# A change to a kernel

A Trainium2 kernel in raw Bass for eight cores. Each change is traced through the code before it is run; then its result is given, and at the end why.

## The inputs

From the reference program:

~~~python
kernel_name = 'mk_hybrid_d1_jaxref_1024_0c121e'
~~~

The reference program's inputs, by name, type and shape, before any split over the cores:

~~~text
L0_attn_a_x: float32 [8, 4096, 1024]
L0_attn_a_Wq: float32 [2048, 1024]
L0_attn_a_Wkv_down: float32 [64, 1024]
L0_attn_a_Wk_up: float32 [2048, 64]
L0_attn_a_Wv_up: float32 [2048, 64]
L0_attn_a_Wo: float32 [1024, 2048]
L0_attn_b_W_A: float32 [1024, 1024]
L0_attn_b_W_B: float32 [1024, 1024]
L0_attn_b_W_C: float32 [1024, 1024]
L0_ffn_signatures_raw: float32 [64, 1024]
L0_ffn_knot_values: float32 [8]
L0_ffn_temperature: float32 [1]
L0_ffn_compress_w1: float32 [1024, 256]
L0_ffn_compress_b1: float32 [256]
L0_ffn_compress_w2: float32 [256, 2]
L0_ffn_compress_b2: float32 [2]
L0_ffn_spline_w1: float32 [64, 2, 16]
L0_ffn_spline_b1: float32 [64, 16]
L0_ffn_spline_w2: float32 [64, 16, 1]
L0_ffn_spline_b2: float32 [64, 1]
L0_ffn_directions: float32 [64, 1024]
L0_ffn_norm_gamma: float32 [1024]
L0_ffn_norm_beta: float32 [1024]
L0_ffn_output_scale: float32 [1]
~~~

## The kernel

This version passes the check below. Parts that the changes do not touch are left out, as marked.

~~~python
import numpy as np
from contextlib import ExitStack
import concourse.bass as bass
import concourse.mybir as mybir
from concourse.bass_utils import run_bass_kernel_spmd
F32 = mybir.dt.float32
BF16 = mybir.dt.bfloat16
AF = mybir.ActivationFunctionType
ALU = mybir.AluOpType
AX = mybir.AxisListType
T = 4096
D = 1024
# ... lines 13 to 15 left out
SEMS = (
    "ar_ld at_e at_oc at_ov at_pv at_s bd_g bd_p bd_r bd_v cn_g cp_p cp_v cst_pool cst_sp ct_ld "
    "cw_ld cw_p di_ld di_p fb_p fb_v gb_ld ge_a h0_g isq_v ks_ld0 ks_ld1 ks_ld2 ks_ld3 ks_ld4 ks_p "
# ... lines 19 to 26 left out
def build_nc():
    nc = bass.Bass("TRN2", target_bir_lowering=False)
    I = {}
    def inp(name, shape, dt=F32):
        I[name] = nc.dram_tensor(name, shape, dt, kind="ExternalInput").ap()
# ... lines 32 to 44 left out
    xout = nc.dram_tensor("xout", [T, D], F32, kind="ExternalOutput").ap()
    xres = nc.dram_tensor("xres", [T, D], F32, kind="Internal").ap()
    def dscr(name, shape, dt):
        return nc.dram_tensor(name, shape, dt, kind="Internal").ap()
# ... lines 49 to 53 left out
    with ExitStack() as stack:
# ... lines 55 to 73 left out
        isg2 = isig[:, 6:7]
        isg4 = isig[:, 7:8]
        uf = [sbt(f"uf{w}", [128, 8]) for w in range(3)]
        spv = sbt("spv", [128, 16])
        negC = sbt("negC", [128, 32])
        lmx = sbt("lmx", [128, 16])
        epsv = sbt("epsv", [128, 1])
        halfv = sbt("halfv", [128, 32])
        mhalfv = sbt("mhalfv", [128, 2])
        onesq = sbt("onesq", [128, 128])
        indab = sbt("indab", [128, 256], BF16)
        bn6 = sbt("bn6", [128, 48])
        mvb = sbt("mvb", [128, 64])
        mvv = mvb.rearrange("p (i s) -> p i s", s=2)
        rsd = sbt("rsd", [128, 32])
        nbs = sbt("nbs", [128, 32])
        s1A, ssA, m2A, veA, rsA, nbA = [sbt(f"lnA{i}", [128, 2]) for i in range(6)]
        s1B, ssB, m2B, veB, rsB, muB = [sbt(f"lnB{i}", [128, 2]) for i in range(6)]
        s1C, ssC, m2C, veC, rsC, nbC = [sbt(f"lnC{i}", [128, 2]) for i in range(6)]
        cps = sbt("cps", [128, 4])
        cpt = sbt("cpt", [128, 4])
        tcl = sbt("tcl", [128, 16])
        tcc = sbt("tcc", [128, 16])
        sga = isig[:, 4:5]
        sba = isig[:, 5:6]
        gts = sbt("gts", [128, 16])
        eqs = sbt("eqs", [128, 16])
        ohc = sbt("ohc", [128, 16])
        ohl = sbt("ohl", [128, 16])
        mxs = sbt("mxs", [128, 4])
        pcs = sbt("pcs", [128, 128])
        prd = sbt("prd", [128, 128])
        oh_b = sbt("oh_b", [128, 128], BF16)
        ohT = sbt("ohT", [64, 256], BF16)
        hm1 = sbt("hm1", [128, 32])
        hm2 = sbt("hm2", [128, 32])
        mgs = sbt("mgs", [128, 4])
        mag = sbt("mag", [128, 2])
        BIG1 = sbt("BIG1", [128, 32768], BF16)
        BIG2 = sbt("BIG2", [128, 32768], BF16)
        WA = sbt("WA", [128, 16384], BF16)
        SCR = sbt("SCR", [128, 6144])
        SCB = sbt("SCB", [128, 8192], BF16)
        psA = pst("psA", [128, 2048])
        psB = pst("psB", [128, 2048])
        psA_b = psA.bitcast(BF16)
        psB_b = psB.bitcast(BF16)
        S = {n: stack.enter_context(nc.semaphore(n)) for n in SEMS}
        def f8(ap):
            return ap.rearrange("p (f n) -> p f n", f=8)
        def dram8(ap):
            return ap.rearrange("(c p) n -> p c n", p=128)
        xn = BIG1[:, 0:8 * T]
# ... lines 127 to 132 stand in the diff
            for dst, src in (
                (onesr_f[:], I["onesr"]), (w8_f[:], I["w8"]), (cj_t[:], I["cj"]),
                (cb1_c[:], I["cb1c"]), (cb2_t[:], I["cb2"]),
                (srow[0:1, 0:8], I["knots"]), (srow[0:1, 8:9], I["temp"]),
                (srow[0:1, 9:10], I["osc"]), (SUF[0:64, 3072:4096], I["sraw"]),
            ):
                y.dma_start(out=dst, in_=src).then_inc(S["cst_sp"], 16)
        def pool_setup_loads(g):
            g.dma_start(out=idn_b[:], in_=I["idn"]).then_inc(S["cst_pool"], 16)
            g.dma_start(out=spl_b[:], in_=I["spl"]).then_inc(S["cst_pool"], 16)
            g.dma_start(out=cw2_b[:].rearrange("p (c n) -> p c n", c=2),
                        in_=I["cw2"].rearrange("(c p) n -> p c n", p=128)).then_inc(S["cst_pool"], 16)
            g.dma_start(out=SUB[0:64, 2048:2056], in_=I["ind8"]).then_inc(S["cst_pool"], 16)
        def pool_setup(g):
            g.memset(epsv[:], 1e-5).then_inc(S["cn_g"], 1)
            g.memset(halfv[:], 0.5).then_inc(S["cn_g"], 1)
# ... lines 149 to 162 stand in the diff
            g.tensor_copy(SUB[64:72, 0:D], SUF[0:8, 2048:3072]).then_inc(S["set_g"], 1)
            g.wait_ge(S["set_g"], 2)
        def dve_setup(v):
            sv = S["set_v"]
            v.wait_ge(S["cst_sp"], 16 * N_CST_SP)
            v.tensor_tensor(srow[0:1, 16:23], srow[0:1, 1:8], srow[0:1, 0:7], ALU.subtract).then_inc(sv, 1)
            v.tensor_scalar_add(srow[0:1, 26:27], srow[0:1, 8:9], 1e-6).then_inc(sv, 1)
            v.wait_ge(sv, 2)
            v.reciprocal(srow[0:1, 24:25], srow[0:1, 26:27]).then_inc(sv, 1)
            v.tensor_copy(srow[0:1, 23:24], srow[0:1, 0:1]).then_inc(sv, 1)
            v.tensor_copy(srow[0:1, 25:26], srow[0:1, 9:10]).then_inc(sv, 1)
            v.wait_ge(S["set_p"], 1)
            v.tensor_copy(dkn[:, 0:8], psB[:, 1536:1544]).then_inc(sv, 1)
            v.tensor_copy(itemp[:], psB[:, 1544:1545]).then_inc(sv, 1)
            v.tensor_copy(oscb[:], psB[:, 1545:1546]).then_inc(sv, 1)
            v.wait_ge(sv, 7)
            v.tensor_scalar_mul(thsc[:], itemp[:], 0.5).then_inc(sv, 1)
            sraw = SUF[0:64, 3072:4096]
            v.tensor_single_scalar(SUF[0:64, 0:D], sraw, 0.3, ALU.is_gt).then_inc(sv, 1)
            v.tensor_single_scalar(SUF[0:64, 1024:2048], sraw, -0.3, ALU.is_lt).then_inc(sv, 1)
            v.wait_ge(sv, 11)
            v.tensor_tensor(SUF[0:64, 2048:3072], SUF[0:64, 0:D], SUF[0:64, 1024:2048],
                            ALU.subtract).then_inc(sv, 1)
            v.wait_ge(sv, 12)
            v.wait_ge(S["set_p"], 2)
            v.tensor_single_scalar(SUF[0:8, 0:D], psB[0:8, 0:1024], 0.0, ALU.is_gt).then_inc(sv, 1)
            v.tensor_single_scalar(SUF[0:8, 1024:2048], psB[0:8, 0:1024], 0.0, ALU.is_lt).then_inc(sv, 1)
            v.wait_ge(sv, 14)
            v.tensor_tensor(SUF[0:8, 2048:3072], SUF[0:8, 0:D], SUF[0:8, 1024:2048],
                            ALU.subtract).then_inc(sv, 1)
            for fc in range(8):
                v.wait_ge(S["set_p"], 3 + fc)
                v.tensor_copy(sigsT[:, fc * 72:(fc + 1) * 72], psB_b[:, 3072:3144]).then_inc(sv, 1)
        def pe_setup(t):
            t.wait_ge(S["set_v"], 5)
            t.matmul(psB[:, 1536:1546], onesr_f[:], srow[0:1, 16:26], start=True, stop=True).then_inc(S["set_p"], 1)
            t.wait_ge(S["set_g"], 1)
            t.wait_ge(S["cst_pool"], 16 * N_CST_POOL)
            for n in range(2):
                ins = t.matmul(psB[0:8, n * 512:(n + 1) * 512], SUB[0:64, 2048:2056],
                               SUB[0:64, n * 512:(n + 1) * 512], start=True, stop=True)
            ins.then_inc(S["set_p"], 1)
            t.wait_ge(S["set_g"], 2)
            t.wait_ge(S["set_v"], 15)
            for fc in range(8):
                if fc:
                    t.wait_ge(S["set_v"], 15 + fc)
                t.transpose(psB_b[:, 3072:3136], SUB[0:64, fc * 128:(fc + 1) * 128], idn_b[0:64, 0:64])
                t.transpose(psB_b[:, 3136:3144], SUB[64:72, fc * 128:(fc + 1) * 128],
                            idn_b[64:72, 64:72]).then_inc(S["set_p"], 1)
        NT = T // 128
        NXB = 5
        PROJ = {6: 0, 7: 1, 8: 2, 9: 3, 10: 4, 12: 5, 14: 6, 16: 7}
        WQ_STEP = {2: (0, 1), 3: (2, 3), 4: (4, 5), 5: (6, 7)}
        qTp = BIG2[:, 0:4 * T]
# ... lines 218 to 225 stand in the diff
        wvn = WA[:, 15360:16384]
        wkn = BIG2[:, 14336:15360]
        sqb = SCR.bitcast(BF16)[:, 10240:11264]
        def XT(i):
            return SCR[:, (i % NXB) * 1024:(i % NXB + 1) * 1024]
        def XNT(i):
            return SCB[:, (i % 4) * 1024:(i % 4 + 1) * 1024]
        def TP(i):
            return psA_b[:, (i % 2) * 1024:(i % 2 + 1) * 1024]
        def pr_bank(g):
            return psA[:, 1024 + (g % 2) * 512:1536 + (g % 2) * 512]
        def pr_dst(nb, c):
            if c == 0:
                return latT[:, nb * 512:(nb + 1) * 512]
            return qTp[:, (4 * nb + c - 1) * 512:(4 * nb + c) * 512]
        def sp_front(y):
            for i in range(NT):
                if i >= NXB:
                    y.wait_ge(S["l1_ap"], i - NXB + 1)
                y.dma_start(out=XT(i), in_=I["x"][i * 128:(i + 1) * 128, :]).then_inc(S[f"xn_ld{i % NXB}"], 16)
        def pool_front_loads(g):
            g.dma_start(out=wkn.rearrange("p (c n) -> p c n", c=16),
                        in_=I["wku"].rearrange("(c p) n -> p c n", p=128)).then_inc(S["wk_ld"], 16)
            for q in range(4):
                g.dma_start(out=WQN[:, q * 4096:(q + 1) * 4096].rearrange("p (c n) -> p c n", c=4),
                            in_=I["wq"].rearrange("(c p) n -> p c n", p=128)[:, q * 4:(q + 1) * 4, :]
                            ).then_inc(S[f"wq_ld{q}"], 16)
            for d in range(2):
                g.dma_start(out=WQPv[:, :, 512 + d * 64:576 + d * 64],
                            in_=dram8(I["wkvT"])).then_inc(S["kv_ld"], 16)
            g.dma_start(out=wvn.rearrange("p (c n) -> p c n", c=16),
                        in_=I["wvu"].rearrange("(c p) n -> p c n", p=128)).then_inc(S["wv_ld"], 16)
        def pool_front(g):
            g.wait_ge(S["wq_p"], 8)
            g.dma_start(out=WQN.rearrange("p (c n) -> p c n", c=16),
                        in_=I["woT"].rearrange("(c p) n -> p c n", p=128)).then_inc(S["wo_w"], 16)
            for nb in range(8):
                for c in range(5):
                    n = 5 * nb + c
                    if c in (0, 2, 4):
                        g.wait_ge(S["pr_v"], 3 * nb + c // 2 + 1)
                    else:
                        g.wait_ge(S["pr_a"], 2 * nb + (c + 1) // 2)
                    if n >= 2:
                        g.wait_ge(S["bd_p"], n - 1)
                    sl = pr_dst(nb, c)
                    g.tensor_tensor(sqb[:, (n % 2) * 512:(n % 2 + 1) * 512], sl, sl, ALU.mult).then_inc(S["bd_g"], 1)
            g.wait_ge(S["pr_p"], 40)
            g.memset(ub[0], 0.03125).then_inc(S["sp_i"], 1)
            g.memset(ub[1], 0.03125).then_inc(S["sp_i"], 1)
            g.dma_start(out=f8(WN[0]), in_=dram8(I["wa"])).then_inc(S["sn_ld0"], 16)
            g.dma_start(out=f8(WN[1]), in_=dram8(I["waT"])).then_inc(S["t1_ld"], 16)
            g.dma_start(out=f8(WN[2]), in_=dram8(I["wb"])).then_inc(S["sn_ld1"], 16)
            g.wait_ge(S["fb_p"], 8)
# ... lines 280 to 292 left out
        def dve_nbias(v, j):
            v.wait_ge(S["l1_r"], 2 * j + 2)
            v.scalar_tensor_tensor(nbs[:, 2 * j:2 * j + 2], mvv[:, 2 * j:2 * j + 2, 0], -1.0,
                                   rsd[:, 2 * j:2 * j + 2], ALU.mult, ALU.mult).then_inc(S["l1_nb"], 1)
# ... lines 297 to 320 left out
                    ins = t.transpose(TP(i)[:, fc * 128:(fc + 1) * 128], XNT(i)[:, fc * 128:(fc + 1) * 128], idn_b[:])
                ins.then_inc(S["l1_tp"], 1)
        def pe_wqp(t, h):
            if h == 0:
                t.wait_ge(S["wk_ld"], 16)
                t.wait_ge(S["set_v"], 23)
            if h % 2 == 0:
                t.wait_ge(S[f"wq_ld{h // 2}"], 16)
            if h:
                t.wait_ge(S["wq_a"], h)
            for mc in range(8):
                for dc in range(2):
                    c = 2 * h + dc
                    ins = t.matmul(psB[:, 1536 + mc * 64:1600 + mc * 64],
                                   WQN[:, c * 1024 + mc * 128:c * 1024 + (mc + 1) * 128],
                                   wkn[:, c * 64:(c + 1) * 64], start=(dc == 0), stop=(dc == 1))
            ins.then_inc(S["wq_p"], 1)
        def act_wqp(s, h):
            s.wait_ge(S["wq_p"], h + 1)
            s.copy(WQPv[:, :, h * 64:(h + 1) * 64],
                   psB[:, 1536:2048].rearrange("p (c m) -> p c m", c=8)).then_inc(S["wq_a"], 1)
        def wait_pr_free(e, g):
            nb, c = divmod(g, 5)
            if c in (0, 2, 4):
                e.wait_ge(S["pr_v"], 3 * nb + c // 2 + 1)
            else:
                e.wait_ge(S["pr_a"], 2 * nb + (c + 1) // 2)
        def pe_proj(t, nb):
            if nb == 0:
                t.wait_ge(S["wq_a"], 8)
                t.wait_ge(S["kv_ld"], 32)
                t.wait_ge(S["set_v"], 23)
            t.wait_ge(S["l1_te"], 4 * nb + 4)
            for c in range(5):
                g = 5 * nb + c
                m0 = 512 if c == 0 else (c - 1) * 128
                if g >= 2:
                    wait_pr_free(t, g - 2)
                for kc in range(8):
                    ins = t.matmul(pr_bank(g), WQP[:, kc * 640 + m0:kc * 640 + m0 + 128],
                                   xn[:, kc * T + nb * 512:kc * T + (nb + 1) * 512],
                                   start=(kc == 0), stop=(kc == 7))
                ins.then_inc(S["pr_p"], 1)
                if c == 1:
                    t.wait_ge(S["pr_v"], 3 * nb + 1)
                    if nb:
                        t.wait_ge(S["lt_v"], nb)
                    for k in range(4):
                        o = nb * 512 + k * 128
                        ins = t.transpose(psB_b[:, 2048 + k * 64:2112 + k * 64], latT[0:64, o:o + 128], idn_b[0:64, 0:64])
                    ins.then_inc(S["lt_p"], 1)
                if c >= 2:
                    pe_bound(t, 5 * nb + c - 2)
            pe_bound(t, 5 * nb + 3)
# ... lines 375 to 381 stand in the diff
            for a in range(1 if n % 5 == 0 else 2):
                ins = t.matmul(psB[:, a * 512:(a + 1) * 512], indab[:, a * 128:(a + 1) * 128],
                               sqb[:, (n % 2) * 512:(n % 2 + 1) * 512], start=True, stop=True)
            ins.then_inc(S["bd_p"], 1)
        def dve_bound(v, n):
            nb, c = divmod(n, 5)
            v.wait_ge(S["bd_p"], n + 1)
            if c == 0:
                v.reduce_max(lmx[:, nb:nb + 1], psB[:, 0:512], axis=AX.X).then_inc(S["bd_v"], 1)
            else:
                v.reduce_max(negC[:, nb * 4 + c - 1:nb * 4 + c], psB[:, 0:1024], axis=AX.X).then_inc(S["bd_v"], 1)
        def dve_pev(v, nb, c):
            g = 5 * nb + c
            v.wait_ge(S["pr_p"], g + 1)
            v.tensor_copy(pr_dst(nb, c), pr_bank(g)).then_inc(S["pr_v"], 1)
        def dve_proj(v, nb):
# ... lines 398 to 405 stand in the diff
            dve_bound(v, 5 * nb + 1)
            dve_pev(v, nb, 4)
            for c in range(2, 5):
                dve_bound(v, 5 * nb + c)
        def act_proj(s, nb):
            for c in (1, 3):
                g = 5 * nb + c
                s.wait_ge(S["pr_p"], g + 1)
                s.copy(pr_dst(nb, c), pr_bank(g)).then_inc(S["pr_a"], 1)
        def pe_front(t):
            for j in range(17):
                if j < 16:
                    pe_tr(t, j)
                for h in WQ_STEP.get(j, ()):
                    pe_wqp(t, h)
                if j in PROJ:
                    pe_proj(t, PROJ[j])
        def dve_front(v):
            for j in range(18):
                if j < 16:
                    dve_stats(v, j)
                if 1 <= j < 17:
                    dve_nbias(v, j - 1)
                if j - 1 in PROJ:
                    dve_proj(v, PROJ[j - 1])
            v.wait_ge(S["bd_v"], 40)
            v.reduce_max(lmx[:, 8:9], lmx[:, 0:8], axis=AX.X).then_inc(S["bd_v"], 1)
            v.wait_ge(S["bd_v"], 41)
            v.tensor_scalar(negC[:], negC[:], lmx[:, 8:9], None, ALU.mult).then_inc(S["bd_v"], 1)
# ... lines 435 to 441 stand in the diff
                if 1 <= j < 17:
                    act_apply(s, j - 1)
                if j >= 2:
                    act_tev(s, j - 2)
                for h in WQ_STEP.get(j - 2, ()):
                    act_wqp(s, h)
                if j - 1 in PROJ:
                    act_proj(s, PROJ[j - 1])
        NKT = T // 128
# ... lines 451 to 457 stand in the diff
        VB = BIG1[:, 28672:29696]
        JK = [BIG1[:, 29696:30720], WA[:, 10240:11264]]
        ub = [BIG1[:, 30720:31744], BIG1[:, 31744:32768], WA[:, 15360:16384]]
        OC = SCR[:, 4096:5120]
        ORC = SCR[:, 5120:6144]
        FB = psB[:, 1024:2048]
        FB_b = psB_b[:, 2048:4096]
        SLOTS_SP = [(k, w) for w in range(3) for k in range(NIT)]
        NSLOT = len(SLOTS_SP)
        A_AT, A_STEP = 20, 22
        SIG_AT = 254
        BC_AT = [264 + 31 * k for k in range(NIT)] + [626 + 30 * k for k in range(NIT)]
        XP = [WN[0], WN[1], SCR.bitcast(BF16)[:, 0:8192], SCB[:, 0:8192]]
        NLEV = 8
        NUNIT = 24 * NLEV - 8
        POW_ST = {3: m16_d, 4: m32_d, 5: m64_d, 6: m128_d, 7: m256_d}
        def item_tiles(kind, a):
            if kind in "gn":
                return 1
            return 2 if kind == "v" or (kind == "u" and a % 24 >= 16) else 4
        def items():
            out = [(1 + 2 * g, "v", g, 0) for g in range(8)]
            free, u, bc, g1 = 17, 0, 0, False
            def put(n, kind, a, h=0):
                out.append((n, kind, a, h))
                return n + item_tiles(kind, a)
            sums = 0
# ... lines 485 to 491 stand in the diff
                    free = put(put(n, "s", k, 0), "s", k, 1)
                elif n < SIG_AT:
                    if u < 24 and n >= A_AT + A_STEP and (n + 4 - A_AT) // A_STEP == k:
                        free = put(n, "u", u)
                        u += 1
                    else:
                        free = n + 1
                elif not g1:
                    free = put(n, "g", 0)
                    g1 = True
                    free += 6
                elif bc < 2 * NIT and n >= BC_AT[bc]:
                    free = put(put(n, "s", NIT + bc, 0), "s", NIT + bc, 1)
                    bc += 1
                elif bc == NIT and ("g", 1) not in [(i[1], i[2]) for i in out] and n >= BC_AT[NIT - 1] + 16:
                    free = put(n, "g", 1)
                elif u < NUNIT:
                    if u % 24 == 0 and free == out[-1][0] + item_tiles(*out[-1][1:3]) and out[-1][1] == "u":
                        n += 2
                    free = put(n, "u", u)
# ... lines 512 to 518 stand in the diff
        X_OF = {i[1:]: x for x, i in enumerate(IT)}
        XU_LAST = X_OF["u", NUNIT - 1, 0]
        IT_OF = {i[0]: x for x, i in enumerate(IT)}
        E_OF = {i[0] + item_tiles(i[1], i[2]) + 1: x for x, i in enumerate(IT) if i[1] != "n"}
        V_AT = [IT[X_OF["s", i, 1]][0] + 5 for i in range(NSLOT)]
# ... lines 524 to 530 stand in the diff
        def lev_out(l):
            return (XP[2], XP[3]) if l % 2 == 0 else (XP[0], XP[1])
        def fb(x):
            return FB[:, (x % 2) * 512:(x % 2 + 1) * 512]
        def pe_item(t, x, q):
            kind, a, h = IT[x][1:]
            if q == 0 and x >= 2:
                t.wait_ge(S["fb_v"], x - 1)
            if kind == "v":
                hp, n = divmod(a, 2)
                hd, dc = divmod(q, 2)
                c = 2 * (2 * hp + hd) + dc
                if x == 0 and q == 0:
                    t.wait_ge(S["wo_w"], 16)
                    t.wait_ge(S["wv_ld"], 16)
                ins = t.matmul(fb(x)[hd * 64:(hd + 1) * 64, :], wvn[:, c * 64:(c + 1) * 64],
                               WQN[:, c * 1024 + n * 512:c * 1024 + (n + 1) * 512], start=(dc == 0), stop=(dc == 1))
                last = q == 3
            elif kind == "s":
                k, w = SLOTS_SP[a]
                if q == 0 and h == 0:
                    if k == 0:
                        t.wait_ge(S[f"sn_ld{w}"], 16)
                        t.wait_ge(S["sp_i"], w + 1)
                    else:
                        t.wait_ge(S[f"sp_u{w}"], k)
                ins = t.matmul(fb(x), ub[w][:, q * 128:(q + 1) * 128], WSP[w][:, q * 1024 + h * 512:q * 1024 + (h + 1) * 512],
                               start=(q == 0), stop=(q == 7))
                last = q == 7
# ... lines 560 to 565 stand in the diff
                if q == 0:
                    if a == 0:
                        t.wait_ge(S["t1_ld"], 16)
                    elif r == 0:
                        t.wait_ge(S["fb_v"], X_OF["u", a - 1, 0] + 1)
                if r < 16:
                    hh, mc = divmod(r, 8)
                    nat, tr = lev_in(l)
                    ins = t.matmul(fb(x), nat[:, q * 1024 + mc * 128:q * 1024 + (mc + 1) * 128],
                                   tr[:, q * 1024 + hh * 512:q * 1024 + (hh + 1) * 512], start=(q == 0), stop=(q == 7))
                else:
                    b = r - 16
                    ins = t.transpose(FB_b[:, (x % 2) * 1024 + q * 128:(x % 2) * 1024 + (q + 1) * 128],
                                      lev_out(l)[1][:, q * 1024 + b * 128:q * 1024 + (b + 1) * 128], idn_b[:])
                last = q == 7
            if last:
                ins.then_inc(S["fb_p"], 1)
            return last
        def pe_attn(t):
            t.wait_ge(S["pr_v"], 24)
            t.wait_ge(S["pr_a"], 16)
            t.wait_ge(S["lt_v"], 8)
            t.wait_ge(S["l1_te"], 32)
            def emit_QK(n):
                s, kt = divmod(n, NKT)
                if n >= 2:
                    t.wait_ge(S["at_e"], n - 1)
                for a in range(2):
                    ins = t.matmul(psA[:, (n % 2) * 1024 + a * 512:(n % 2) * 1024 + (a + 1) * 512],
                                   latT[a * 64:(a + 1) * 64, kt * 128:(kt + 1) * 128],
                                   qTp[a * 64:(a + 1) * 64, s * 512:(s + 1) * 512], start=True, stop=True)
                ins.then_inc(S["at_s"], 1)
            def emit_PV(n):
                s, kt = divmod(n, NKT)
                t.wait_ge(S["at_e"], n + 1)
# ... lines 601 to 609 stand in the diff
            for n in range(NTL + 12):
                if n + 2 < NTL:
                    emit_QK(n + 2)
                if n in IT_OF:
                    x, q = IT_OF[n], 0
                if x is not None:
                    for _ in range(4 if IT[x][1] == "u" and IT[x][2] % 24 >= 16 else 2):
                        if x is not None and pe_item(t, x, q):
                            x = None
                        q += 1
                if n < NTL:
                    emit_PV(n)
        def act_attn(s):
            s.wait_ge(S["bd_v"], 42)
            s.activation(negC[:], negC[:], AF.Ln, bias=epsv[:]).then_inc(S["bd_r"], 1)
            s.wait_ge(S["bd_r"], 1)
            s.activation(negC[:], negC[:], AF.Exp, scale=0.5).then_inc(S["bd_r"], 1)
            s.wait_ge(S["bd_v"], 43)
            s.wait_ge(S["pr_p"], 40)
# ... lines 629 to 635 stand in the diff
            for i in range(NSLOT):
                k, w = SLOTS_SP[i]
                if k < NIT - 1:
                    g.wait_ge(S["sp_j"], jn(i) + 1)
                    g.tensor_tensor(spv[:, 8 + w:9 + w], spv[:, w:w + 1], mhalfv[:, 0:1], ALU.pow).then_inc(S["sp_rn"], 1)
                else:
                    if w == 1:
                        g.wait_ge(S["fb_p"], X_OF["s", i, 1] + 1)
                        g.wait_ge(S["sp_j"], jn(i))
                        g.dma_start(out=f8(WN[2]), in_=dram8(I["wc"])).then_inc(S["sn_ld2"], 16)
                    if w < 2:
                        g.wait_ge(S["fb_v"], X_OF["g", w, 0] + 1)
                        g.tensor_tensor(isig[:, w:w + 1], isig[:, w:w + 1], halfv[:, 0:1], ALU.pow).then_inc(S["sg_g"], 1)
            g.wait_ge(S["at_pv"], 16 * NKT)
            g.dma_start(out=f8(WBT), in_=dram8(I["wbT"])).then_inc(S["wb_ld"], 16)
            g.wait_ge(S["sp_j"], jn(NSLOT))
            g.dma_start(out=dirs_b, in_=I["dirs"]).then_inc(S["di_ld"], 16)
        def jn(n):
            return sum(9 if k < NIT - 1 else 1 for k, w in SLOTS_SP[:n])
        def rn_count(n):
            return sum(1 for k, w in SLOTS_SP[:n + 1] if k < NIT - 1)
        def dve_out(v, s):
            v.wait_ge(S["at_pv"], NKT * (s + 1))
            if s:
# ... lines 660 to 676 stand in the diff
            if kind == "v":
                v.tensor_copy(WVO[:, a * 512:(a + 1) * 512], fb(x)).then_inc(S["fb_v"], 1)
            elif kind == "s":
                w = SLOTS_SP[a][1]
                if a:
                    v.wait_ge(S["sp_j"], jn(a))
                v.tensor_copy(VB[:, h * 512:(h + 1) * 512], fb(x)).then_inc(S["fb_v"], 1)
                if h:
                    v.wait_ge(S["fb_v"], x + 1)
                    v.scalar_tensor_tensor(JK[jn(a) % 2], VB, 1.0, VB, ALU.mult, ALU.mult,
                                           accum_out=spv[:, w:w + 1]).then_inc(S["sp_j"], 1)
            elif kind == "g":
                v.wait_ge(S["sp_j"], jn(NIT * (a + 1)))
                v.reciprocal(spv[:, 12 + a:13 + a], spv[:, a:a + 1]).then_inc(S["sg_v"], 1)
                v.wait_ge(S["sg_v"], a + 1)
                v.tensor_tensor(isig[:, a:a + 1], fb(x)[:, 0:1], spv[:, 12 + a:13 + a], ALU.mult).then_inc(S["fb_v"], 1)
            else:
                l, r = divmod(a, 24)
                if r == 0 and l >= 5:
                    v.wait_ge(S["pw_st"], 16 * (l - 4))
                if r < 16:
                    hh, mc = divmod(r, 8)
                    dst = lev_out(l)[1][:, mc * 1024 + hh * 512:mc * 1024 + (hh + 1) * 512]
                    if l == 1:
                        if r == 0:
                            v.wait_ge(S["isq_v"], 2)
                        v.tensor_scalar(dst, fb(x), isg4, None, ALU.mult).then_inc(S["fb_v"], 1)
                    else:
                        v.tensor_copy(dst, fb(x)).then_inc(S["fb_v"], 1)
                else:
                    b = r - 16
                    v.tensor_copy(lev_out(l)[0][:, b * 1024:(b + 1) * 1024],
                                  FB_b[:, (x % 2) * 1024:(x % 2 + 1) * 1024]).then_inc(S["fb_v"], 1)
        def dve_spec_dot(v, i, c):
            k, w = SLOTS_SP[i]
            q = jn(i) + 1 + c
            v.wait_ge(S["sp_j"], q - 1)
            v.scalar_tensor_tensor(JK[q % 2], WSP[w][:, c * 1024:(c + 1) * 1024], 1.0, VB, ALU.mult, ALU.mult,
                                   accum_out=uf[w][:, c:c + 1]).then_inc(S["sp_j"], 1)
        def dve_spec_u(v, i):
            k, w = SLOTS_SP[i]
            if k < NIT - 1:
                v.wait_ge(S["sp_j"], jn(i + 1))
                v.wait_ge(S["sp_rn"], rn_count(i))
                v.tensor_scalar(ub[w].rearrange("p (c m) -> p c m", c=8),
                                uf[w][:, 0:8].unsqueeze(2).to_broadcast([128, 8, 128]),
                                spv[:, 8 + w:9 + w], None, ALU.mult).then_inc(S[f"sp_u{w}"], 1)
            else:
                v.wait_ge(S[f"sp_u{w}"], NIT - 1)
                ubv = ub[w].rearrange("p (c m) -> p c m", c=8)[:, :, 0]
                v.scalar_tensor_tensor(uf[w][:, 0:8], ubv, 1.0, ubv, ALU.mult, ALU.mult,
                                       accum_out=spv[:, 4 + w:5 + w]).then_inc(S["sp_uu"], 1)
        def dve_scales(v, w):
            iv = S["isq_v"]
            v.wait_ge(S["sg_g"], w + 1)
            if w == 0:
                v.tensor_tensor(isg2, isig[:, 0:1], isig[:, 0:1], ALU.mult).then_inc(iv, 1)
                v.wait_ge(iv, 1)
                v.tensor_tensor(isg4, isg2, isg2, ALU.mult).then_inc(iv, 1)
                v.reciprocal(sga, isig[:, 0:1]).then_inc(iv, 1)
            else:
                v.wait_ge(iv, 3)
                v.tensor_tensor(sba, sga, isig[:, 1:2], ALU.mult).then_inc(iv, 1)
        def dve_attn(v):
            for n in range(NTL + 24):
                if n and n % NKT == 0 and n <= NTL:
                    dve_out(v, n // NKT - 1)
                if n in E_OF:
                    dve_item(v, E_OF[n])
                if n in N_OF:
                    dve_norm(v, *N_OF[n])
# ... lines 748 to 753 left out
        def sp_attn(y):
            for k, l in enumerate(sorted(POW_ST)):
                y.wait_ge(S["fb_v"], X_OF["u", 24 * l + 15, 0] + 1)
# ... lines 757 to 759 left out
        def pe_sigma_c(t):
            t.wait_ge(S["sp_uu"], 3)
            t.wait_ge(S["fb_v"], NX)
            t.matmul(FB[:, 0:1], onesq[:], spv[:, 6:7], start=True, stop=True).then_inc(S["sp_us"], 1)
        def dve_sigma_c(v):
            v.wait_ge(S["sp_us"], 1)
            v.wait_ge(S["sp_j"], jn(NSLOT))
            v.reciprocal(spv[:, 14:15], spv[:, 2:3]).then_inc(S["sg_v"], 1)
            v.wait_ge(S["sg_v"], 3)
            v.tensor_tensor(isig[:, 2:3], FB[:, 0:1], spv[:, 14:15], ALU.mult).then_inc(S["sg_v"], 1)
# ... lines 770 to 785 left out
        XNB = WA[:, 0:4096]
        xnT = WA[:, 4096:6144]
        X3N = WA[:, 6144:8192]
        cw1_b = WA[:, 8192:10240]
        dirs_b = WA[0:64, 10240:11264]
        hsb = [WA[:, 11264:13312], WA[:, 13312:15360]]
        hge = WA[:, 15360:15872]
# ... lines 793 to 797 left out
        R_d = WA[:, 0:8192]
        CT = R_b
        Y = psA[:, 0:1024]
        TB = [psA_b[:, 2048:3072], psB_b[:, 1024:2048]]
        CWB = psA[:, 1536:2048]
        MI = psB[:, 0:512]
        MI_b = psB_b[:, 0:1024]
        SB = [psB[:, 1024:1536], psB[:, 1536:2048]]
# ... lines 806 to 810 left out
        def rs_sem(q, t, kind):
            return S[f"rs_{kind}{(2 * q + t) % SLOTS}"]
# ... lines 813 to 822 left out
        def sp_tail(y, app):
# ... lines 824 to 838 left out
            if app == 0:
                y.wait_ge(S["pw_st"], 80)
                y.wait_ge(S["fb_p"], XU_LAST + 1)
                y.dma_start(out=gam_t, in_=I["gam"]).then_inc(S["gb_ld"], 16)
                y.wait_ge(S["at_ov"], NOV * NST)
# ... lines 844 to 900 left out
        def pe_dirs(t, app, g, a):
# ... lines 902 to 904 left out
            elif g + 1 < NG:
# ... lines 906 to 912 left out
        def pe_tr2(t, app, g):
            q = app * NG + g
            for a in range(2):
# ... lines 916 to 918 left out
                elif app == 1 and g == 0:
# ... lines 920 to 925 left out
        def square_places():
            out = {}
            for app in range(2):
                for k in range(-2, NG + 2):
                    for kind, g, a in (("c", k - 1, 0), ("c", k - 1, 1), ("a", k + 1, 0), ("a", k + 1, 1),
                                       ("b", k, 0), ("b", k, 1)):
                        if 0 <= g < NG and not (kind == "c" and app == 1):
                            out[kind, app * NG + g, a] = len(out)
            return out
        SQ_AT = square_places()
        def act_sq(s, kind, q, a, src, acc):
            n = SQ_AT[kind, q, a]
# ... lines 938 to 1000 left out
        def dve_ln(v, sem, n, s1, ss, m2, ve):
            v.tensor_tensor(m2[:], s1[:], s1[:], ALU.mult).then_inc(S[sem], 1)
            v.wait_ge(S[sem], n + 1)
            v.scalar_tensor_tensor(ve[:], ss[:], float(D), m2[:], ALU.mult, ALU.subtract).then_inc(S[sem], 1)
            v.wait_ge(S[sem], n + 2)
            v.tensor_scalar(ve[:], ve[:], 1.0 / (D * D), 1e-5, ALU.mult, ALU.add).then_inc(S[sem], 1)
        def dve_x2(v, app, g, a):
# ... lines 1008 to 1013 left out
            v.scalar_tensor_tensor(rs_tile(q, a), Y, scale, rs_tile(q, a), ALU.mult, ALU.add,
# ... lines 1015 to 1022 left out
        def dve_nba(v, app, g):
            q = app * NG + g
            v.wait_ge(S["la_g"], q + 1)
            v.scalar_tensor_tensor(nbA[:], s1A[:], -1.0 / D, rsA[:], ALU.mult, ALU.mult).then_inc(S["la_v"], 1)
# ... lines 1027 to 1039 left out
        def dve_calib(v, n, src, dst):
            rv = S["rt_v"]
            u = pcs.rearrange("p (s j) -> p s j", j=8)
            v.scalar_tensor_tensor(u, src.unsqueeze(2).to_broadcast([128, 16, 8]), 3.5,
                                   cj_t[:].unsqueeze(1).to_broadcast([128, 16, 8]), ALU.mult, ALU.add).then_inc(rv, 1)
# ... lines 1045 to 1047 left out
            v.tensor_tensor(u, u, dkn[:].unsqueeze(1).to_broadcast([128, 16, 8]), ALU.mult).then_inc(rv, 1)
            v.wait_ge(rv, n + 3)
            v.reduce_sum(dst, u, axis=AX.X).then_inc(rv, 1)
        def dve_first(v, n, src, dst):
# ... lines 1052 to 1060 left out
            v.tensor_tensor(e3, e3, w8_f[:].unsqueeze(1).to_broadcast([128, 2, 8]), ALU.mult).then_inc(rv, 1)
# ... lines 1062 to 1074 left out
        def dve_route2(v, app, g):
# ... lines 1076 to 1080 left out
            for a in range(2):
                o4 = ohc[:, a * 8:(a + 1) * 8].unsqueeze(2).to_broadcast([128, 8, 8])
                ins = v.tensor_tensor(prd[:, a * 64:(a + 1) * 64].rearrange("p (c l) -> p c l", c=8),
                                      th3[:, a, :].rearrange("p (c l) -> p c l", c=8), o4, ALU.mult)
# ... lines 1085 to 1092 left out
        def dve_onehot(v, app, g):
# ... lines 1094 to 1096 left out
            for a in range(2):
                ins = v.tensor_tensor(oh_b[:, a * 64:(a + 1) * 64].rearrange("p (c l) -> p c l", c=8),
                                      ohc[:, a * 8:(a + 1) * 8].unsqueeze(2).to_broadcast([128, 8, 8]),
                                      ohl[:, a * 8:(a + 1) * 8].unsqueeze(1).to_broadcast([128, 8, 8]), ALU.mult)
# ... lines 1101 to 1107 left out
        def dve_mag(v, app, g):
# ... lines 1109 to 1119 left out
            v.tensor_tensor(h1, pr[:, :, 0:16], c3[:, :, 0:1].to_broadcast([128, 2, 16]), ALU.mult).then_inc(mv, 1)
            v.tensor_tensor(h2, pr[:, :, 16:32], c3[:, :, 1:2].to_broadcast([128, 2, 16]), ALU.mult).then_inc(mv, 1)
# ... lines 1122 to 1126 left out
            v.scalar_tensor_tensor(h2, h1, 0.0, pr[:, :, 48:64], ALU.max, ALU.mult).then_inc(mv, 1)
# ... lines 1128 to 1132 left out
            v.tensor_scalar(mag[:], mgs[:, 2:4], oscb[:], None, ALU.mult).then_inc(mv, 1)
        def dve_y(v, app, g, a):
# ... lines 1135 to 1141 left out
            v.scalar_tensor_tensor(xnt(q, a), Y, mag[:, a:a + 1], xnt(q, a), ALU.mult, ALU.add,
                                   accum_out=s1B[:, a:a + 1]).then_inc(S["y_v"], 1)
        def dve_lnb(v, app, g):
# ... lines 1145 to 1150 left out
            v.tensor_scalar(muB[:], s1B[:], 1.0 / D, None, ALU.mult).then_inc(S["lb_v"], 1)
        def dve_z(v, app, g, a):
# ... lines 1153 to 1159 left out
            v.scalar_tensor_tensor(tz, xnt(q, a), muB[:, a:a + 1], gam_t, ALU.subtract, ALU.mult).then_inc(S["z_v"], 1)
# ... lines 1161 to 1163 left out
            v.scalar_tensor_tensor(rs_tile(q, a), tz, rsB[:, a:a + 1], rs_tile(q, a), ALU.mult, ALU.add,
                                   accum_out=s1C[:, a:a + 1]).then_inc(S["z_v"], 1)
        def pe_wo(t, g, a):
            if g == 0 and a == 0:
                t.wait_ge(S["at_ov"], NOV * NST)
            if a:
                t.wait_ge(S["x2_v"], 2 * g + 1)
            elif g >= 2:
                t.wait_ge(S["y_v"], 2 * (g - 2) + 2)
            elif g == 1:
                t.wait_ge(S["x2_v"], 2)
            for hp in range(4):
                o = (g // 2 * 4 + hp) * 512 + (g % 2) * 256 + a * 128
                for n in range(2):
                    ins = t.matmul(Y[:, n * 512:(n + 1) * 512], OTp[:, o:o + 128],
                                   WVO[:, hp * 1024 + n * 512:hp * 1024 + (n + 1) * 512], start=(hp == 0), stop=(hp == 3))
            ins.then_inc(S["wo_p"], 1)
        def pe_add_b(t, i, mc, last):
            o = (mc % 2) * 256
            return t.matmul(SB[mc // 2 % 2][:, o:o + 256], idn_b[:], bblk(i)[:, mc * 256:(mc + 1) * 256],
                            start=True, stop=last)
# ... lines 1185 to 1291 left out
        def act_tail0(s):
            s.wait_ge(S["fb_p"], XU_LAST + 1)
# ... lines 1294 to 1341 left out
        def dve_nbc(v, g):
            v.wait_ge(S["lc_g"], g + 1)
            v.scalar_tensor_tensor(nbC[:], s1C[:], -1.0 / D, rsC[:], ALU.mult, ALU.mult).then_inc(S["lc_v"], 1)
# ... lines 1345 to 1380 left out
        def pool_tail0(g):
            g.wait_ge(S["at_pv"], NST * NKT)
# ... lines 1383 to 1413 left out
        def pe_chunk(t):
            for s in range(KSP):
                d = 1 << s
                ps = psA if s % 2 == 0 else psB
# ... lines 1418 to 1446 left out
        def dve_chunk(v):
            for s in range(KSP):
                d = 1 << s
                ps = psA if s % 2 == 0 else psB
# ... lines 1451 to 1492 left out
        def pe_ys(t, g, a):
# ... lines 1494 to 1500 left out
            elif g >= 2:
                t.wait_ge(S["y_v"], 2 * (q - 2) + 2)
            elif g == 1:
# ... lines 1504 to 1679 left out
def kernel(**inputs):
# ... lines 1681 to 1684 left out
    for c, r in enumerate(res.results):
        out[c, token_order()] = np.asarray(r["xout"], np.float32)
    return out
~~~

## The check

Each version is built for the chip and then run in the instruction-level simulator with its race detector on. The run must end, and the outputs must be finite and agree with the reference within bounds. A version can fail by a data race, a semaphore race, a deadlock, NaN or inf, wrong values, a read of memory that it has not written, or a refusal by the build. The simulator fills memory that was never written with NaN and refuses most reads of bytes that still belong to an earlier tile.

## Change 1, to the kernel above

~~~diff
--- before.py
+++ after.py
@@ -127,6 +127,7 @@
         xnv = f8(xn)
         N_CST_SP = 9
         N_CST_POOL = 4
+        NCN = 15
         SUF = BIG2.bitcast(F32)
         SUB = BIG2[:, 10240:14336]
         def sp_setup(y):
@@ -149,14 +150,20 @@
             g.memset(mhalfv[:], -0.5).then_inc(S["cn_g"], 1)
             g.memset(onesq[:], 1.0).then_inc(S["cn_g"], 1)
             g.memset(indab[:], 0.0).then_inc(S["cn_g"], 1)
-            g.memset(LAv[:, :, 0:64], 1.0).then_inc(S["cn_g"], 1)
-            g.memset(LAv[:, :, 128:192], 1.0).then_inc(S["cn_g"], 1)
-            g.wait_ge(S["cn_g"], 7)
+            g.memset(LAZ[:, 64:128], 0.0).then_inc(S["cn_g"], 1)
+            g.memset(ONZ[:], 0.0).then_inc(S["cn_g"], 1)
+            g.memset(SEL[:], 0.0).then_inc(S["cn_g"], 1)
+            g.wait_ge(S["cn_g"], 8)
+            g.memset(ONZ[:, 0:32], 1.0).then_inc(S["cn_g"], 1)
+            g.wait_ge(S["cn_g"], NCN)
             g.memset(indab[0:64, 0:128], 1.0).then_inc(S["cn_g"], 1)
-            g.wait_ge(S["cn_g"], 8)
+            g.wait_ge(S["cn_g"], 10)
             g.memset(indab[64:128, 128:256], 1.0).then_inc(S["cn_g"], 1)
+            for j in range(4):
+                g.wait_ge(S["cn_g"], 11 + j)
+                g.memset(SEL[j * 32:(j + 1) * 32, (j % 2) * 64:(j % 2 + 1) * 64], 0.03125).then_inc(S["cn_g"], 1)
             g.wait_ge(S["set_v"], 12)
-            g.wait_ge(S["cn_g"], 9)
+            g.wait_ge(S["cn_g"], NCN)
             g.tensor_copy(SUB[0:64, 0:D], SUF[0:64, 2048:3072]).then_inc(S["set_g"], 1)
             g.wait_ge(S["set_v"], 15)
             g.wait_ge(S["set_g"], 1)
@@ -218,8 +225,10 @@
         OTp = BIG2[:, 4 * T:8 * T]
         WQN = BIG2[:, 16384:32768]
         latT = WA[:, 0:4096]
-        LA = WA[:, 4096:10240]
-        LAv = LA.rearrange("p (k c) -> p k c", c=192)
+        LAv = WA[:, 4096:6144].rearrange("p (k c) -> p k c", c=64)
+        LAZ = WA[:, 6144:6272]
+        ONZ = WA[:, 6272:6400]
+        SEL = WA.bitcast(F32)[:, 3200:3328]
         WQP = WA[:, 10240:15360]
         WQPv = WQP.rearrange("p (c m) -> p c m", m=640)
         WVO = WA[:, 11264:15360]
@@ -375,7 +384,7 @@
             pe_bound(t, 5 * nb + 4)
         def pe_bound(t, n):
             if n == 0:
-                t.wait_ge(S["cn_g"], 9)
+                t.wait_ge(S["cn_g"], NCN)
             t.wait_ge(S["bd_g"], n + 1)
             if n:
                 t.wait_ge(S["bd_v"], n)
@@ -398,8 +407,10 @@
             dve_pev(v, nb, 0)
             v.wait_ge(S["lt_p"], nb + 1)
             if nb == 0:
-                v.wait_ge(S["cn_g"], 9)
-            v.tensor_copy(LAv[:, 4 * nb:4 * nb + 4, 64:128],
+                v.wait_ge(S["cn_g"], NCN)
+            if nb == 0:
+                v.tensor_copy(LAZ[:, 0:64], psB_b[:, 2048:2112])
+            v.tensor_copy(LAv[:, 4 * nb:4 * nb + 4, :],
                           psB_b[:, 2048:2304].rearrange("p (k c) -> p k c", k=4)).then_inc(S["lt_v"], 1)
             dve_pev(v, nb, 2)
             dve_bound(v, 5 * nb)
@@ -435,7 +446,7 @@
             v.wait_ge(S["bd_r"], 2)
             v.tensor_scalar(negC[:], negC[:], -0.0625 * 1.01, -1.0, ALU.mult, ALU.add).then_inc(S["bd_v"], 1)
         def act_front(s):
-            s.wait_ge(S["cn_g"], 9)
+            s.wait_ge(S["cn_g"], NCN)
             for j in range(18):
                 if j < 16:
                     act_rstd(s, j)
@@ -451,7 +462,7 @@
         NST = 32
         NTL = NST * NKT
         NIT = 11
-        NOV = 10
+        NOV = 4
         WN = [BIG1[:, w * 8192:(w + 1) * 8192] for w in range(3)]
         WSP = [WN[0], WN[2], WN[2]]
         PT = BIG1[:, 24576:28672]
@@ -485,7 +496,7 @@
             while u < NUNIT or bc < 2 * NIT or sums < NST:
                 n = free
                 k = (n - A_AT) // A_STEP
-                if False:
+                if sums < NST and n >= 32 * (sums + 1) + 2:
                     free = put(n, "n", sums)
                     sums += 1
                 elif n >= A_AT and k < NIT and ("s", k) not in [(i[1], i[2]) for i in out]:
@@ -512,7 +523,6 @@
                     u += 1
                 else:
                     free = n + 1
-                    sums = NST
             return out
         IT = items()
         NX = len(IT)
@@ -524,7 +534,7 @@
         D_OF = {V_AT[i] + 1 + c: (i, c) for i in range(NSLOT) if SLOTS_SP[i][0] < NIT - 1 for c in range(8)}
         U_OF = {V_AT[i] + (10 if SLOTS_SP[i][0] < NIT - 1 else 1): i for i in range(NSLOT)}
         G_OF = {IT[X_OF["g", w, 0]][0] + 5: w for w in range(2)}
-        N_OF = {NKT * (s + 1) + 2 + 2 * j: (s, j) for s in range(NST) for j in range(10)}
+        N_OF = {IT[X_OF["n", s, 0]][0] + 2 + 2 * j: (s, j) for s in range(NST) for j in range(5)}
         assert IT[-1][0] <= NTL + 8 and XU_LAST < NX
         def lev_in(l):
             return (XP[0], XP[1]) if l % 2 == 0 else (XP[2], XP[3])
@@ -560,6 +570,10 @@
             elif kind == "g":
                 t.wait_ge(S["sp_uu"], a + 1)
                 ins = t.matmul(fb(x)[:, 0:1], onesq[:], spv[:, 4 + a:5 + a], start=True, stop=True)
+                last = True
+            elif kind == "n":
+                t.wait_ge(S["at_oc"], a + 1)
+                ins = t.matmul(fb(x), SEL[:], OC[:, 512:1024], start=True, stop=True)
                 last = True
             else:
                 l, r = divmod(a, 24)
@@ -601,9 +615,20 @@
                 if kt == 0 and s:
                     t.wait_ge(S["at_oc"], s)
                 p = PT[:, (n % 4) * 1024:(n % 4 + 1) * 1024]
-                t.matmul(psB[:, 0:512], LAv[:, kt, 64:192], p[:, 0:512], start=(kt == 0), stop=(kt == NKT - 1))
-                t.matmul(psB[:, 512:1024], LAv[:, kt, 0:128], p[:, 512:1024], start=(kt == 0),
-                         stop=(kt == NKT - 1)).then_inc(S["at_pv"], 1)
+                if kt == 0:
+                    t.matmul(psB[:, 0:512], LAZ[:], p[:, 0:512], start=True, stop=False)
+                else:
+                    t.matmul(psB[0:64, 0:512], LAv[:, kt, :], p[:, 0:512], start=False, stop=(kt == NKT - 1))
+                ins = t.matmul(psB[64:128, 0:512], LAv[:, kt, :], p[:, 512:1024], start=False, stop=(kt == NKT - 1))
+                if kt % 2:
+                    for j in range(4):
+                        pj = PT[:, ((n - 1) % 4 + j // 2) * 1024 + (j % 2) * 512:((n - 1) % 4 + j // 2) * 1024 + (j % 2 + 1) * 512]
+                        if kt == 1 and j == 0:
+                            ins = t.matmul(psB[:, 512:1024], ONZ[:], pj, start=True, stop=False)
+                        else:
+                            ins = t.matmul(psB[j * 32:(j + 1) * 32, 512:1024], ONZ[:, 0:32], pj, start=False,
+                                           stop=(kt == NKT - 1))
+                ins.then_inc(S["at_pv"], 1)
             emit_QK(0)
             emit_QK(1)
             x, q = None, 0
@@ -629,7 +654,7 @@
             for n in range(NTL):
                 s.wait_ge(S["at_s"], n + 1)
                 if n >= 4:
-                    s.wait_ge(S["at_pv"], n - 3)
+                    s.wait_ge(S["at_pv"], n - 3 + (n + 1) % 2)
                 s.activation(PT[:, (n % 4) * 1024:(n % 4 + 1) * 1024], psA[:, (n % 2) * 1024:(n % 2 + 1) * 1024], AF.Exp,
                              bias=negC[:, n // NKT:n // NKT + 1], scale=0.0625).then_inc(S["at_e"], 1)
         def pool_attn(g):
@@ -660,17 +685,15 @@
                 v.wait_ge(S["at_ov"], NOV * s)
             v.tensor_copy(OC, psB[:, 0:1024]).then_inc(S["at_oc"], 1)
         def dve_norm(v, s, j):
+            x = X_OF["n", s, 0]
             if j == 0:
-                v.wait_ge(S["at_oc"], s + 1)
-            if j < 8:
-                a, c = j // 4, (j % 4) * 128
-                v.reciprocal(ORC[a * 64:(a + 1) * 64, c:c + 128],
-                             OC[64 - a * 64:128 - a * 64, a * 512 + c:a * 512 + c + 128]).then_inc(S["at_ov"], 1)
+                v.wait_ge(S["fb_p"], x + 1)
+            if j < 4:
+                v.reciprocal(ORC[:, j * 128:(j + 1) * 128], FB[:, (x % 2) * 512 + j * 128:(x % 2) * 512 + (j + 1) * 128]
+                             ).then_inc(S["fb_v" if j == 3 else "at_ov"], 1)
             else:
-                a = j - 8
-                v.wait_ge(S["at_ov"], NOV * s + 4 * a + 4)
-                v.tensor_tensor(OTp[a * 64:(a + 1) * 64, s * 512:(s + 1) * 512], OC[a * 64:(a + 1) * 64, a * 512:(a + 1) * 512],
-                                ORC[a * 64:(a + 1) * 64, 0:512], ALU.mult).then_inc(S["at_ov"], 1)
+                v.wait_ge(S["fb_v"], x + 1)
+                v.tensor_tensor(OTp[:, s * 512:(s + 1) * 512], OC[:, 0:512], ORC[:, 0:512], ALU.mult).then_inc(S["at_ov"], 1)
         def dve_item(v, x):
             kind, a, h = IT[x][1:]
             v.wait_ge(S["fb_p"], x + 1)
~~~

### Trace

1. The diff in order.
 - `NCN = 15` is a new total for semaphore `cn_g`.
 - `pool_setup`: the two LAv memsets go. Memsets of LAZ, ONZ, SEL, `ONZ[:, 0:32]` and four SEL blocks come in, with new `cn_g` thresholds.
 - Views in WA: LAv now 4096:6144, LAZ 6144:6272, ONZ 6272:6400, SEL as fp32 3200:3328.
 - `pe_bound`, `dve_proj`, `act_front`: waits go from 9 to NCN. `dve_proj` also copies into LAZ.
 - NOV goes from 10 to 4. `items()` emits "n" items and N_OF is taken from them. `pe_item` gets an "n" branch using one FB bank.
 - `emit_PV`: narrower matmuls into psB 0:512 and 512:1024. `act_attn`: the `at_pv` threshold changes.
 - `dve_norm`: reciprocals read FB, followed by one multiply. Semaphores `fb_v`, `at_ov`.

2. Views. SEL is fp32 3200:3328, which is bf16 6400:6656. LAZ ends at 6272 and ONZ at 6400, so all lie apart, below the old LA end of 10240 and clear of WQP at 10240. SEL starts at byte 12800, a multiple of 4. No new allocation is made.

3. `cn_g` in `pool_setup`, counted by hand.
 - epsv 1, halfv 2, mhalfv 3, onesq 4, indab 5. The old code then had two LAv memsets to reach `wait_ge(S["cn_g"], 7)`, which agrees.
 - New: LAZ 6, ONZ 7, SEL 8. `wait_ge 8` is met. `ONZ[:, 0:32]` brings 9.
 - Next comes `g.wait_ge(S["cn_g"], NCN)`, which asks for 15.
 - Only behind it on the same queue stand `indab[0:64, 0:128]` (10), `indab[64:128, 128:256]` (11) and the four SEL memsets (12 to 15).

4. Question: can another engine supply the missing six? The old total was 9: seven memsets plus two indab memsets, all in `pool_setup`, and every consumer waited for exactly 9. The new sum is 8 + 1 + 2 + 4 = 15, again all in `pool_setup`. The thresholds after the bad wait are 10, then 11 to 14, then 15, which fit only if all increments come from this queue. PE, ACT and DVE merely wait for NCN. The printed lines show no other incrementer. The Pool sequencer therefore stands at count 9 waiting for 15, and its own later memsets are the only source. The Trainium skill's page on hangs names an unsatisfiable set of semaphore waits as a usual cause.

5. What the stop holds up. `act_front` begins with `s.wait_ge(S["cn_g"], NCN)`, so ACT never starts its front. `pe_setup` waits for `set_g` 1, which Pool issues after its stuck wait, so PE stops after its first matmul. `dve_setup` waits for `set_p` 2 and stops too. The wait is straight-line code, so the stop occurs on every schedule.

6. Could the build refuse first? The Python assertion `IT[-1][0] <= NTL + 8` asks for at most 1032.
 - Early phase, start 17 to 254: each 22-tile step holds an "s" pair of 8 tiles and up to about three "u" items, so the `u < 24` cap is roughly reached.
 - After 254: remaining units about 544 tiles, 22 "s" pairs 176, about 25 "n", two "g" plus 6, and level gaps about 14. The sum ends near 1020.
 - The last "n" needs n >= 32·32 + 2 = 1026. That is within 1032, with a modest margin.
 - N_OF then reaches 1026 + 10 = 1036, below the DVE loop's NTL + 24. The PE loop's end of 1036 covers 1026.

7. Operand legality. The "n" matmul has an fp32 stationary [128,128] and moving [128,512], with a 512-column output in one bank. Narrow PV outputs start at partitions 0, 32, 64 and 96, the column tile positions the Trainium skill's TensorE page allows. `dve_norm` takes one PSUM input per reciprocal and writes SBUF; the multiply reads SBUF only. Nothing is refused on the printed rules.

8. PSUM bits in `emit_PV`. At kt=0 the 128-column LAZ matmul with `start=True` covers all four quadrants of bank 0, writing zeros into 64:128 because LAZ 64:128 is zero; the second matmul then adds there. At kt=1 the ONZ matmul opens the sum bank with zeros in 32:128 and j = 1 to 3 add. The Trainium skill's PSUM page gives the clearing as the bank times the written quadrants, so both groups open properly. LAZ 0:64 is written by DVE before the LAv copy whose `lt_v` PE awaits; that closes its first read.

9. PT reuse. At odd n, PV reads slots (n-1)%4 and n%4. ACT at n=4 waits for `at_pv` 4 - 3 + 1 = 2, i.e. PV 0 and 1; at n=5 it waits for 2 + 0 = 2, which covers slot 1. Slot 0 is therefore not overwritten before the paired sum. This closes.

10. Norm counters. `at_ov` per strip: j = 0, 1, 2 give three and j = 4 one, total 4 = NOV. `fb_v` gets one at j = 3.

11. Order on `fb_v`. For an "n" item starting at n0, j = 3 falls at n0+8, while a following 4-tile "u" from n0+1 is evacuated at n0+1+4+1 = n0+6. Its increment precedes the "n" increment. PE item x+2 waits for `fb_v` x+1, which that earlier increment can meet while reciprocals j = 2 and 3 still read the same FB bank. This is a possible second fault, but it lies in the attention phase, far behind the setup.

12. Weighing. The wait for 15 at count 9 in `pool_setup` is met first and is certain on every schedule. The bank reuse of step 11 is never reached. The forecast is a hang during setup, with Pool, ACT, PE and DVE waiting for ever.

Verdict before the run: it deadlocks (chance of passing: 2 in 100).

### Result

The version deadlocked.

~~~text
DeadlockException: Deadlock detected!
simulate(): machine quiescent with 5 timeline(s) still parked — deadlock:
  Core 0: PL waits for an instruction of its own.
  Core 0: PL is stuck at I-31192 (EventSemaphore, just before kernel.py:159): cn_g (Sem110) is 9 and must be >= 15. PL I-31193 (Memset, kernel.py:159) would add 1, but comes 1 instruction after this wait, on the same engine; 5 more instructions would add to it.
  Core 0: PE is stuck at I-48 (EventSemaphore, just before kernel.py:209): set_g (Sem183) is 0 and must be >= 1. PL I-31206 (TensorCopy, kernel.py:167) would add 1, but comes 14 instructions after I-31192, where PL is stuck; 1 more instruction would add to it.
  Core 0: ACT is stuck at I-20102 (EventSemaphore, just before kernel.py:309): cn_g (Sem110) is 9 and must be >= 15. PL I-31193 (Memset, kernel.py:159) would add 1, but comes 1 instruction after I-31192, where PL is stuck; 5 more instructions would add to it.
  Core 0: DVE is stuck at I-25169 (EventSemaphore, just before kernel.py:195): set_p (Sem184) is 1 and must be >= 2. PE I-51 (Matmult, kernel.py:209) would add 1, but comes 3 instructions after I-48, where PE is stuck; 8 more instructions would add to it.
  Core 0: SP is stuck at I-31739 (EventSemaphore, just before kernel.py:254): l1_ap (Sem134) is 0 and must be >= 1. ACT I-20112 (Activation, kernel.py:317) would add 1, but comes 10 instructions after I-20102, where ACT is stuck; 31 more instructions would add to it.
~~~

## Trying a fix

Step 3 found it: PL at I-31192, line 159, holds `cn_g` at 9 and wants 15; the other four stops follow. The wait must ask for 9. The bank reuse of step 11 is mended too: all four reciprocals must precede the next item's `fb_v` increment.

~~~diff
--- before.py
+++ after.py
@@ -156,5 +156,5 @@
             g.wait_ge(S["cn_g"], 8)
             g.memset(ONZ[:, 0:32], 1.0).then_inc(S["cn_g"], 1)
-            g.wait_ge(S["cn_g"], NCN)
+            g.wait_ge(S["cn_g"], 9)
             g.memset(indab[0:64, 0:128], 1.0).then_inc(S["cn_g"], 1)
             g.wait_ge(S["cn_g"], 10)
@@ -535,5 +535,5 @@
         U_OF = {V_AT[i] + (10 if SLOTS_SP[i][0] < NIT - 1 else 1): i for i in range(NSLOT)}
         G_OF = {IT[X_OF["g", w, 0]][0] + 5: w for w in range(2)}
-        N_OF = {IT[X_OF["n", s, 0]][0] + 2 + 2 * j: (s, j) for s in range(NST) for j in range(5)}
+        N_OF = {IT[X_OF["n", s, 0]][0] + 2 + 2 * j: (s, j) for s in range(NST) for j in range(2)}
         assert IT[-1][0] <= NTL + 8 and XU_LAST < NX
         def lev_in(l):
@@ -689,7 +689,7 @@
             if j == 0:
                 v.wait_ge(S["fb_p"], x + 1)
-            if j < 4:
-                v.reciprocal(ORC[:, j * 128:(j + 1) * 128], FB[:, (x % 2) * 512 + j * 128:(x % 2) * 512 + (j + 1) * 128]
-                             ).then_inc(S["fb_v" if j == 3 else "at_ov"], 1)
+                for c in range(4):
+                    v.reciprocal(ORC[:, c * 128:(c + 1) * 128], FB[:, (x % 2) * 512 + c * 128:(x % 2) * 512 + (c + 1) * 128]
+                                 ).then_inc(S["fb_v" if c == 3 else "at_ov"], 1)
             else:
                 v.wait_ge(S["fb_v"], x + 1)
~~~

Nine increments precede the wait, so setup runs on to 15. The reciprocals now stand at n0+2, after the previous item's evacuation at n0+1 at the latest and before the next one's at n0+4 at the earliest; `fb_v` then counts in item order for PE and for the multiply. `at_ov` stays at four per strip. The risks left are faults in left-out lines that the hang hid. Chance of passing: 80 in 100.

The patched version passed the check.

The pass confirms the wait for 9; the `fb_v` hunks were never run apart, so their need is unproven, and nothing was run on a chip. The patch cures the hang and gives up the spacing of the reciprocals over loop steps. "The wait must ask for 9" is too strict: any count up to 9 would do, because the wait for 8 in front of it already covers the first `indab` memset.

## Why change 1 failed

An in-order queue cannot pass a wait that only its own later instructions satisfy. The rule comes from the code and the message. Before the change the wait at this place asked for 7, and seven memsets stood in front of it; the full total, 9, was asked for only after the last `indab` memset. By the same rule a chip would hang too (not run).

The trace in hindsight. The forecast was right. Steps 3 and 4 decided it. Step 5 names the stops of ACT, PE and DVE as the message prints them, but leaves out SP, and so does the list of waiting engines in step 12. Step 8 holds on the printed lines.

Step 6 rests partly on estimates ("about 544 tiles"); the build did finish, so its assertion held. Step 11's order holds on the printed lines: item x+1 can raise `fb_v` before the reciprocals of the "n" item end. Whether the check would report it stays open, since the patched version mended it together with the wait.

To carry over. When a semaphore's total becomes a named constant, check each wait that uses it on the engine that also makes the increments: the increments issued before that wait, together with those that other engines can add without waiting for this one's instructions behind that wait, must reach the constant.
